# A change to a kernel

A Trainium2 kernel in raw Bass. Each change is traced through the code before it is run; then its result is given, and at the end why.

## The inputs

From the reference program:

~~~python
kernel_name = 'mk_seq_postln_d1_jaxref_r8_812c93'
~~~

The reference program's inputs, by name, type and shape:

~~~text
L0_attn_hidden_states: float32 [4, 256, 256]
L0_attn_W_in: float32 [10304, 256]
L0_attn_conv_w: float32 [6144, 4]
L0_attn_conv_b: float32 [6144]
L0_attn_dt_bias: float32 [64]
L0_attn_A_log: float32 [64]
L0_attn_D: float32 [64]
L0_attn_norm_weight: float32 [4096]
L0_attn_W_out: float32 [256, 4096]
L0_ffn_sim_matrix: float32 [256, 32]
L0_ffn_gates: float32 [32]
L0_ffn_w_q: float32 [32, 64, 256]
L0_ffn_w_k: float32 [32, 64, 256]
L0_ffn_w_v: float32 [32, 64, 256]
L0_ffn_o_weights: float32 [32, 64, 256]
~~~

## The kernel

This version passes the check below. Parts that the changes do not touch are left out, as marked.

~~~python
from contextlib import ExitStack
import concourse.bass as bass
from concourse import mybir
F32 = mybir.dt.float32
F32R = mybir.dt.float32r
BF16 = mybir.dt.bfloat16
ALU = mybir.AluOpType
ACT = mybir.ActivationFunctionType
AX_X = mybir.AxisListType.X
P = 128
BATCH, SEQ, DM = 4, 256, 256
TOK = BATCH * SEQ
NTT = TOK // P
KT = DM // P
HEADS, HD, NSTATE, GROUPS = 64, 64, 128, 8
HG = HEADS // GROUPS
PAIRS = HG // 2
GCH = HG * HD
XT = GCH // P
CONV_T = XT + 2
NT = CONV_T + XT
TAPS = 4
BLK = 3 * P
NPART = 3
HALF = TOK // 2
EPS = 1e-5
EXPERTS, EH = 32, 64
QUART = 4
EHQ = EH // QUART
TOPK = EXPERTS // 2
NEG = -3.4028234663852886e38
CONV_U = 2 * CONV_T
GATE_U = 2 * XT
UNITS = CONV_U + GATE_U
QS = BATCH * PAIRS
BESIDE = [
    [("u", 0), ("x0", 1), ("u", 1)], [("x1", 1), ("u", 2)], [("s", 1), ("u", 3)], [("u", 4)],
    [("x0", 2), ("u", 5)], [("x1", 2), ("u", 6)], [("s", 2), ("u", 7)], [("q", 0), ("oa", 0)],
    [("ob", 0), ("x0", 3)], [("x1", 3), ("u", 8)], [("s", 3), ("u", 9)], [("q", 1), ("oa", 1)],
    [("ob", 1)], [("u", 10)], [("u", 11)], [("q", 2), ("oa", 2)],
]
MISC = ([("x0", 0), ("x1", 0), ("s", 0)]
        + [use for step in BESIDE for use in step if use[0] not in ("u", "ob")] + [("q", 3), ("oa", 3)])
MISCS = len(MISC)
MISC_AT = {use: i for i, use in enumerate(MISC)}
DT_STEPS, CS_STEPS, LN2 = 3, 29, 47
LN1, V_SEQ, V_NORM, V_EXP, V_ROUTE = 19, 28, 29, 46, 50
CONSTS = 15
def kernel_body(nc, xT, x_rows, w_in, w_dt, conv_wb, dt_bias, a_log, d_norm,
                          w_out, sim, gates, w_v, w_o, out):
    with ExitStack() as ctx:
        def sb(name, shape, dt=F32):
            return ctx.enter_context(nc.sbuf_tensor(name, shape, dt))
        def sem(name):
            return ctx.enter_context(nc.semaphore(name))
        cs_l_dram = nc.dram_tensor("cs_l_dram", (BATCH, NPART, HEADS, BLK), BF16, kind="Internal").ap()
        cs_s_dram = nc.dram_tensor("cs_s_dram", (BATCH, NPART, HEADS, SEQ), BF16, kind="Internal").ap()
# ... lines 58 to 65 left out
        cs_l = [sb(f"cs_l{k}", [2 * NPART, HG, BLK], BF16) for k in range(2)]
        cs_s = [sb(f"cs_s{k}", [2 * NPART, HG, SEQ], BF16) for k in range(2)]
        mix = [sb(f"mix{k}", [P, 2, BLK]) for k in range(2)]
        score = [sb(f"score{k}", [P, BLK]) for k in range(2)]
        y = [sb(f"y{k}", [P, XT, SEQ]) for k in range(2)]
        squares = sb("squares", [P, XT, SEQ])
        sq_half = sb("sq_half", [P, 2, SEQ])
        sq_sum = sb("sq_sum", [P, SEQ])
        wo_raw = sb("wo_raw", [P, XT, DM])
        wo_nw = sb("wo_nw", [P, XT, DM])
        acc = sb("acc", [P, NTT, DM])
        res = sb("res", [P, NTT, DM])
        dt_tok = sb("dt_tok", [P, NTT, HEADS])
        ident = sb("ident", [P, P])
        mask = sb("mask", [P, BLK])
        ones = sb("ones", [P, P])
        taps_of = [sb(f"taps{k}", [P, CONV_T, TAPS + 1]) for k in range(2)]
        dnw = [sb(f"dnw{k}", [P, 2, XT]) for k in range(2)]
# ... lines 84 to 104 left out
        def head_rows(t, k, w=TOK):
            return t[0:HEADS, k * TOK:k * TOK + w]
# ... lines 107 to 117 left out
        NB = EHQ * QUART * BATCH
# ... lines 119 to 123 left out
        def bank(name):
            return ctx.enter_context(nc.psum_tensor(name, [P, 512], F32))
        proj = [bank("proj0"), bank("proj1")]
        lmat = ctx.enter_context(nc.psum_tensor("lmat", [P, 2, 512], F32))
# ... lines 128 to 140 left out
        consts = sem("consts")
# ... lines 142 to 149 left out
        proj_ready = sem("proj_ready")
        tap_done = sem("tap_done")
        conv_done = sem("conv_done")
        gate_done = sem("gate_done")
        silu_done = sem("silu_done")
        misc_ready = sem("misc_ready")
        misc_free = sem("misc_free")
        l_ready = sem("l_ready")
        relu_done = sem("relu_done")
        exp_done = sem("exp_done")
        mix_done = sem("mix_done")
        y_ready = sem("y_ready")
        y_free = sem("y_free")
        gated = sem("gated")
        sq_done = sem("sq_done")
# ... lines 165 to 176 left out
        def misc_no(g, kind, b):
            return g * MISCS + MISC_AT[(kind, b)]
        def misc_bank(kind, b):
            return misc[MISC_AT[(kind, b)] % 2]
        def conv_tile(k, j):
            return conv[k][:, j * TOK:(j + 1) * TOK]
        block = ctx.enter_context(nc.Block())
        @block.sync
        def _(sp):
# ... lines 186 to 188 left out
            sp.dma_start(alog[:, :], a_log).then_inc(small_loaded, 16)
            sp.dma_start(w_raw[:, 0:NT * KT * P], w_in[0]).then_inc(w_loaded, 16)
            for k in range(2):
                sp.dma_start(taps_of[k][:, :, :], conv_wb[k]).then_inc(taps_loaded[k], 16)
            sp.dma_start(dnw[0][:, :, :], d_norm[0]).then_inc(dnw_loaded[0], 16)
            sp.dma_start(simw[:, :, :], sim).then_inc(small_loaded, 16)
            sp.dma_start(sig[:, :], gates).then_inc(small_loaded, 16)
# ... lines 196 to 203 left out
            sp.wait_ge(cs_stored, 2 * 16 * BATCH)
            sp.wait_ge(consts, CONSTS)
            def load_cs(g, b):
                h = slice(HG * g, HG * g + HG) if isinstance(g, int) else bass.ds(HG * g, HG)
                sp.dma_start(cs_l[b % 2][0:NPART, :, :], cs_l_dram[b, :, h, :]).then_inc(cs_loaded[b % 2], 16)
                sp.dma_start(cs_s[b % 2][NPART:2 * NPART, :, :], cs_s_dram[b, :, h, :]) \
                    .then_inc(cs_loaded[b % 2], 16)
            load_cs(0, 0)
            load_cs(0, 1)
            def step(g, k, weights, next_group):
                if weights:
                    sp.wait_ge(conv_done, CONV_U * (g + 1))
                    sp.dma_start(taps_of[k][:, :, :], conv_wb[g + 2]).then_inc(taps_loaded[k], 16)
                    sp.wait_ge(w_lo_done, 2 * g + 4)
                    sp.dma_start(w_raw[:, 0:NT * KT * P], w_in[g + 2]).then_inc(w_loaded, 16)
                if next_group:
                    sp.wait_ge(gated, 1 + BATCH * g)
                    sp.dma_start(dnw[1 - k][:, :, :], d_norm[g + 1]).then_inc(dnw_loaded[1 - k], 16)
                    sp.wait_ge(wo_scaled, g + 1)
                    sp.dma_start(wo_raw[:, :, :], w_out[g + 1]).then_inc(wo_loaded, 16)
                for b in range(BATCH):
                    if not next_group and b >= 2:
                        continue
                    sp.wait_ge(l_ready, QS * g + PAIRS * (b + 1))
                    if b < 2:
                        load_cs(g, b + 2)
                    else:
                        load_cs(g + 1, b - 2)
            with sp.Fori(0, (GROUPS - 2) // 2) as i:
                step(2 * i, 0, True, True)
                step(2 * i + 1, 1, True, True)
            step(GROUPS - 2, 0, False, True)
            sp.wait_ge(gated, 1 + BATCH * (GROUPS - 1))
            for q in range(QUART):
                sp.dma_start(wv_sb[32 * q:32 * q + 32], w_v[:, EHQ * q:EHQ * (q + 1), :]).then_inc(experts_loaded, 16)
# ... lines 239 to 248 left out
        def _(pe):
            def unit(n, u):
                j, half = (u // 2, u % 2) if u < CONV_U else \
                    (CONV_T + (u - CONV_U) % XT, (u - CONV_U) // XT)
                if u == 0:
                    pe.wait_ge(w_lo_done, 2 * n + 1)
                if u == CONV_U:
                    pe.wait_ge(w_lo_done, 2 * n + 2)
                if u in (0, 1):
                    if not (isinstance(n, int) and n == 0):
                        pe.wait_ge(gate_done, GATE_U * n - 1 + u)
                elif u < CONV_U + 2:
                    pe.wait_ge(conv_done, CONV_U * n + u - 1)
                else:
                    pe.wait_ge(gate_done, GATE_U * n + u - CONV_U - 1)
                parts = [(w, x, k) for k in range(KT) for w, x in ((w_hi, x_hi), (w_hi, x_lo), (w_lo, x_hi))]
                for i, (w, x, k) in enumerate(parts):
                    mm = pe.matmul(proj[u % 2][:, :], lhsT=w[:, j, k, :],
                                   rhs=x[:, k, half * HALF:(half + 1) * HALF],
                                   start=(i == 0), stop=(i == len(parts) - 1))
                mm.then_inc(proj_ready, 1)
            def misc_wait(g, kind, b):
                pe.wait_ge(misc_free, misc_no(g, kind, b) + 1)
            def turn(g, k, b, c):
                if b == 0 and c == 0:
                    pe.wait_ge(silu_done, 3 * g + 3)
                misc_wait(g, f"x{c}", b)
                for j in range(XT):
                    mm = pe.transpose(misc_bank(f"x{c}", b)[:, j * P:(j + 1) * P],
                                      conv_tile(k, j)[:, b * SEQ + c * P:b * SEQ + (c + 1) * P], ident[:, :])
                mm.then_inc(misc_ready, 1)
            def scores(g, k, b):
                misc_wait(g, "s", b)
                bt, ct = conv_tile(k, XT), conv_tile(k, XT + 1)
                t0 = b * SEQ
                pe.matmul(misc_bank("s", b)[:, 0:SEQ], lhsT=bt[:, t0:t0 + P], rhs=ct[:, t0:t0 + SEQ],
                          start=True, stop=True)
                pe.matmul(misc_bank("s", b)[:, SEQ:BLK], lhsT=bt[:, t0 + P:t0 + SEQ],
                          rhs=ct[:, t0 + P:t0 + SEQ], start=True, stop=True).then_inc(misc_ready, 1)
            def differences(g, q):
                b, p = q // PAIRS, q % PAIRS
                if p == 0:
                    pe.wait_ge(cs_loaded[b % 2], 32 * (2 * g + b // 2 + 1))
                pe.wait_ge(mix_done, QS * g + q + 1)
                for i in range(2):
                    h = 2 * p + i
                    pe.matmul(lmat[:, i, 0:SEQ], lhsT=cs_s[b % 2][:, h, 0:P],
                              rhs=cs_l[b % 2][:, h, 0:SEQ], start=True, stop=True)
                    mm = pe.matmul(lmat[:, i, SEQ:BLK], lhsT=cs_s[b % 2][:, h, P:SEQ],
                                   rhs=cs_l[b % 2][:, h, SEQ:BLK], start=True, stop=True)
                mm.then_inc(l_ready, 1)
            def mixed(g, q):
                b, p = q // PAIRS, q % PAIRS
                pe.wait_ge(mix_done, QS * g + q + 2)
                pe.wait_ge(y_free, QS * g + q + 1)
                yp = yps[q % 2]
                for i in range(2):
                    ch = slice((2 * p + i) * HD, (2 * p + i + 1) * HD)
                    pe.matmul(yp[i * HD:(i + 1) * HD, P:SEQ], lhsT=xdt[b % 2][:, 1, ch],
                              rhs=mix[q % 2][:, i, SEQ:BLK], start=True, stop=False,
                              skip_group_check=True)
                for i in range(2):
                    ch = slice((2 * p + i) * HD, (2 * p + i + 1) * HD)
                    mm = pe.matmul(yp[i * HD:(i + 1) * HD, 0:SEQ], lhsT=xdt[b % 2][:, 0, ch],
                                   rhs=mix[q % 2][:, i, 0:SEQ], start=False, stop=True,
                                   skip_group_check=True)
                mm.then_inc(y_ready, 1)
            def sum_squares(g, b):
                misc_wait(g, "q", b)
                pe.wait_ge(sqsum_done, BATCH * g + b + 1)
                for t in range(2):
                    mm = pe.matmul(misc_bank("q", b)[:, t:t + 1], lhsT=sq_sum[:, t * P:(t + 1) * P],
                                   rhs=ones[:, 0:1], start=True, stop=True)
                mm.then_inc(misc_ready, 1)
            def project_out(g, b, t):
                if t == 0:
                    misc_wait(g, "oa", b)
                    if b == 0:
                        pe.wait_ge(wo_scaled, g + 1)
                for j in range(XT):
                    mm = pe.matmul(misc_bank("oa", b)[:, t * DM:(t + 1) * DM],
                                   lhsT=y[b % 2][:, j, t * P:(t + 1) * P], rhs=wo_nw[:, j, :],
                                   start=(j == 0), stop=(j == XT - 1))
                if t == 1:
                    mm.then_inc(misc_ready, 1)
            def open_group(g, k):
                turn(g, k, 0, 0)
                turn(g, k, 0, 1)
                scores(g, k, 0)
                differences(g, 0)
            def step(g, k, project):
                for q in range(QS):
                    if q >= 1:
                        differences(g, q)
                        mixed(g, q - 1)
                    for what, i in BESIDE[q]:
                        if what == "u":
                            if project:
                                unit(g + 1, i)
                        elif what in ("x0", "x1"):
                            turn(g, k, i, int(what[1]))
                        elif what == "s":
                            scores(g, k, i)
                        elif what == "q":
                            sum_squares(g, i)
                        else:
                            project_out(g, i, ("oa", "ob").index(what))
                if project:
                    unit(g + 1, CONV_U)
                project_out(g, BATCH - 2, 1)
                mixed(g, QS - 1)
                if project:
                    unit(g + 1, CONV_U + 1)
                if project:
                    for u in range(CONV_U + 2, CONV_U + 6):
                        unit(g + 1, u)
                sum_squares(g, BATCH - 1)
                project_out(g, BATCH - 1, 0)
                if project:
                    unit(g + 1, CONV_U + 6)
                project_out(g, BATCH - 1, 1)
                if project:
                    unit(g + 1, CONV_U + 7)
                    open_group(g + 1, 1 - k)
            pe.wait_ge(x_lo_done, 1)
            pe.wait_ge(small_loaded, 16 * 5)
            for half in range(2):
                for k in range(KT):
                    mm = pe.matmul(proj[half][0:HEADS, :], lhsT=wdt[:, k, :],
                                   rhs=x_raw[:, k, half * HALF:(half + 1) * HALF],
                                   start=(k == 0), stop=(k == KT - 1))
                mm.then_inc(dt_ps, 1)
            pe.wait_ge(consts, CONSTS)
            pe.wait_ge(v_step, DT_STEPS)
            for t in range(NTT):
# ... lines 384 to 436 left out
            for b in range(BATCH):
# ... lines 438 to 445 left out
                if b == 1:
                    pe.wait_ge(tail_v, V_ROUTE + 3)
                    for bb in range(BATCH):
                        for k in range(KT):
                            mm = pe.transpose(lmat[0:EH, bb // 2, (bb % 2) * DM + k * P:(bb % 2) * DM + (k + 1) * P],
                                              woT[:, k, :, bb], ident[:, :])
                    mm.then_inc(wo_turned, 1)
            pe.wait_ge(tail_v, V_ROUTE + 4)
            for t in range(NTT):
# ... lines 455 to 458 left out
                pe.matmul(yps[t % 2][:, 0:DM], lhsT=comb[:, b, (t % 2) * P:(t % 2 + 1) * P],
                          rhs=wo_b[:, b, :], start=True, stop=True).then_inc(tail_pe, 1)
        @block.scalar
        def _(act):
            def split_hi(n, part):
                lo, hi = (0, CONV_T) if part == 0 else (CONV_T, NT)
                act.wait_ge(w_loaded, 16 * n + 16)
                if not (isinstance(n, int) and n == 0):
                    act.wait_ge(proj_ready, UNITS * n - (GATE_U if part == 0 else 0))
                act.activation(w_hi[:, lo:hi, :, :].rearrange("p t k c -> p (t k c)"),
                               w_raw[:, lo * KT * P:hi * KT * P], ACT.Copy).then_inc(w_hi_done, 1)
            def first_tap(n, k, u, loads):
                j, half = u // 2, u % 2
                if u == 0 and not (isinstance(n, int) and n < 1):
                    act.wait_ge(gated, 1 + BATCH * (n - 1))
                if u == 0:
                    act.wait_ge(taps_loaded[k], 16 * (loads + 1))
                act.wait_ge(proj_ready, UNITS * n + u + 1)
                act.activation(conv_tile(k, j)[:, half * HALF:(half + 1) * HALF], proj[u % 2][:, :], ACT.Identity,
                               bias=taps_of[k][:, j, TAPS:TAPS + 1],
                               scale=taps_of[k][:, j, TAPS - 1:TAPS]).then_inc(tap_done, 1)
            def silu(n, k, i):
                act.wait_ge(conv_done, CONV_U * n + 4 * (i + 1))
                v = conv[k][:, 2 * i * TOK:2 * (i + 1) * TOK]
                act.activation(v, v, ACT.Silu).then_inc(silu_done, 1)
            def gate_unit(n, u):
                half, j = u // XT, u % XT
                if j == 0:
                    if not (isinstance(n, int) and n == 0):
                        act.wait_ge(gated, 1 + BATCH * (n - 1) + 2 * half + 2)
                    elif half == 0:
                        act.wait_ge(cs_stored, 2 * 16 * BATCH)
                act.wait_ge(proj_ready, UNITS * n + CONV_U + u + 1)
                act.activation(gate[:, j * TOK + half * HALF:j * TOK + (half + 1) * HALF],
                               proj[u % 2][:, :], ACT.Silu).then_inc(gate_done, 1)
            def silus_and_gates(n, k, last):
                gate_unit(n, 0)
                gate_unit(n, 1)
                silu(n, k, 0)
                gate_unit(n, 2)
                gate_unit(n, 3)
                silu(n, k, 1)
                if last is not None:
                    square(*last)
                gate_unit(n, 4)
                gate_unit(n, 5)
                silu(n, k, 2)
                gate_unit(n, 6)
                gate_unit(n, 7)
            def square(g, b):
                act.wait_ge(gated, 1 + BATCH * g + b + 1)
                act.activation(squares[:, :, :], y[b % 2][:, :, :], ACT.Square).then_inc(sq_done, 1)
            def step(turn, k, project, split):
                g = 2 * turn + k
                def first_taps(q):
                    for what, u in BESIDE[q]:
                        if what == "u" and project:
                            first_tap(g + 1, 1 - k, u, turn + k)
                for q in range(QS):
                    b, p = q // PAIRS, q % PAIRS
                    if q >= 1:
                        first_taps(q - 1)
                    act.wait_ge(l_ready, QS * g + q + 1)
                    diag = lmat[:, :, 0:BLK].rearrange("p i (c l) -> p i c l", c=3)[:, :, 0:3:2, :]
                    act.activation(diag, diag, ACT.Relu).then_inc(relu_done, 1)
                    act.wait_ge(relu_done, QS * g + q + 1)
                    act.activation(lmat[:, :, 0:BLK], lmat[:, :, 0:BLK], ACT.Exp, scale=-1.0).then_inc(exp_done, 1)
                    if p == 1 and b >= 1:
                        square(g, b - 1)
                first_taps(QS - 1)
                if split:
                    split_hi(g + 2, 0)
                if project:
                    silus_and_gates(g + 1, 1 - k, (g, BATCH - 1))
                else:
                    square(g, BATCH - 1)
                if split:
                    split_hi(g + 2, 1)
            act.wait_ge(x_loaded, 16)
            act.activation(x_hi[:, :, :], x_raw, ACT.Copy).then_inc(x_hi_done, 1)
            split_hi(0, 0)
# ... lines 540 to 550 left out
            act.activation(sp_abs, sp_abs, ACT.Ln, bias=1.0).then_inc(a_step, 1)
            act.activation(simsq[:, :, :], simw[:, :, :], ACT.Square).then_inc(a_step, 1)
            act.activation(sig[:, :], sig[:, :], ACT.Sigmoid).then_inc(a_step, 1)
            for u in range(CONV_U):
                first_tap(0, 0, u, 0)
            silus_and_gates(0, 0, None)
            split_hi(1, 0)
            split_hi(1, 1)
            with act.Fori(0, (GROUPS - 2) // 2) as i:
                step(i, 0, True, True)
                step(i, 1, True, True)
            step(GROUPS // 2 - 1, 0, True, False)
            step(GROUPS // 2 - 1, 1, False, False)
            for b in range(BATCH):
                act.wait_ge(tail_pe, b + 1)
                act.activation(x1T[:, :, b * SEQ:(b + 1) * SEQ],
                               proj[b % 2][:, :].rearrange("p (k t) -> p k t", k=KT), ACT.Copy).then_inc(tail_a, 1)
            act.wait_ge(tail_v, V_EXP)
            act.activation(small[:, 9, :], small[:, 8, :], ACT.Exp).then_inc(a_step, 1)
# ... lines 570 to 572 left out
            for b in range(BATCH):
                act.wait_ge(tail_pe, 10 + b)
                act.activation(comb[:, b, :], proj[b % 2][0:EH, 0:SEQ], ACT.Copy).then_inc(tail_a, 1)
        @block.vector
        def _(dve):
            steps = [0]
            def chain(ins):
                steps[0] += 1
                ins.then_inc(v_step, 1)
                dve.wait_ge(v_step, steps[0])
            def taps(n, k, u):
                j, half = u // 2, u % 2
                dve.wait_ge(tap_done, CONV_U * n + u + 1)
                src = proj[u % 2][:, :].rearrange("p (b t) -> p b t", t=SEQ)
                dst = conv_tile(k, j)[:, half * HALF:(half + 1) * HALF].rearrange("p (b t) -> p b t", t=SEQ)
                for s in range(1, TAPS):
                    ins = dve.scalar_tensor_tensor(
                        out=dst[:, :, s:SEQ], in0=src[:, :, 0:SEQ - s], scalar=taps_of[k][:, j, TAPS - 1 - s:TAPS - s],
                        in1=dst[:, :, s:SEQ], op0=ALU.mult, op1=ALU.add)
                    if s < TAPS - 1:
                        ins.then_inc(tap_step, 1)
                        dve.wait_ge(tap_step, (TAPS - 2) * (CONV_U * n + u) + s)
                    else:
                        ins.then_inc(conv_done, 1)
            def take_x(g, b, c):
                dve.wait_ge(misc_ready, misc_no(g, f"x{c}", b) + 1)
                src = misc_bank(f"x{c}", b)[:, :].rearrange("p (h c) -> p h c", h=HG)
                h0 = bass.ds(HG * g, HG) if not isinstance(g, int) else slice(HG * g, HG * g + HG)
                dts = dt_tok[:, 2 * b + c, h0].unsqueeze(2).to_broadcast([P, HG, HD])
                dve.tensor_tensor(xdt[b % 2][:, c, :].rearrange("p (h c) -> p h c", h=HG), src, dts,
                                  ALU.mult).then_inc(misc_free, 1)
            def take_score(g, b):
                dve.wait_ge(misc_ready, misc_no(g, "s", b) + 1)
                dve.tensor_tensor(score[b % 2][:, :], misc_bank("s", b)[:, 0:BLK], mask[:, :],
                                  ALU.mult).then_inc(misc_free, 1)
            def mixing(g, q):
                b = q // PAIRS
                if q % PAIRS == 0:
                    dve.wait_ge(misc_free, misc_no(g, "s", b) + 3)
                dve.wait_ge(exp_done, QS * g + q + 1)
                dve.tensor_tensor(mix[q % 2][:, :, :], lmat[:, :, 0:BLK],
                                  score[b % 2][:, :].unsqueeze(1).to_broadcast([P, 2, BLK]),
                                  ALU.mult).then_inc(mix_done, 1)
            def take_y(g, k, q):
                b, p = q // PAIRS, q % PAIRS
                dve.wait_ge(y_ready, QS * g + q + 1)
                ins = dve.scalar_tensor_tensor(
                    out=y[b % 2][:, p, :], in0=conv_tile(k, p)[:, b * SEQ:(b + 1) * SEQ], scalar=dnw[k][:, 0, p:p + 1],
                    in1=yps[q % 2][:, 0:SEQ], op0=ALU.mult, op1=ALU.add)
                ins.then_inc(y_free, 1)
            def take_var(g, b):
                dve.wait_ge(misc_ready, misc_no(g, "q", b) + 1)
                dve.tensor_scalar(var[b % 2][:, :], misc_bank("q", b)[:, 0:2], 1.0 / GCH, EPS,
                                  ALU.mult, ALU.add).then_inc(misc_free, 1)
            def take_out(g, b):
                dve.wait_ge(misc_ready, misc_no(g, "oa", b) + 1)
                dve.wait_ge(rstd_done, BATCH * g + b + 1)
                dve.wait_ge(acc_done, BATCH * g + b + 1)
                for t in range(2):
                    a = acc[:, 2 * b + t, :]
                    ins = dve.scalar_tensor_tensor(out=a, in0=misc_bank("oa", b)[:, t * DM:(t + 1) * DM],
                                                   scalar=rstd[b % 2][:, t:t + 1], in1=a,
                                                   op0=ALU.mult, op1=ALU.add)
                    ins.then_inc(acc_done if t == 0 else misc_free, 1)
            def step(turn, k, project):
                g = 2 * turn + k
                dve.wait_ge(dnw_loaded[k], 16 * (turn + 1))
                def all_taps(q):
                    for what, u in BESIDE[q]:
                        if what == "u" and project:
                            taps(g + 1, 1 - k, u)
                def take(q):
                    for what, b in BESIDE[q]:
                        if what in ("x0", "x1"):
                            take_x(g, b, int(what[1]))
                        elif what == "s":
                            take_score(g, b)
                        elif what == "q":
                            take_var(g, b)
                        elif what == "ob":
                            take_out(g, b)
                for q in range(QS):
                    if q >= 1:
                        all_taps(q - 1)
                    mixing(g, q)
                    if q >= 1:
                        take_y(g, k, q - 1)
                        take(q - 1)
                all_taps(QS - 1)
                take(QS - 1)
                take_y(g, k, QS - 1)
                take_out(g, BATCH - 2)
                take_var(g, BATCH - 1)
                take_out(g, BATCH - 1)
                if project:
                    open_group(g + 1)
            def open_group(g):
                take_x(g, 0, 0)
                take_x(g, 0, 1)
                take_score(g, 0)
            dve.memset(acc[:, :, :], 0.0).then_inc(acc_done, BATCH)
            dve.memset(mean_w[:, :], 1.0 / SEQ).then_inc(misc_free, 2)
            dve.memset(mhalf[:, :], -0.5).then_inc(mix_done, 1)
            dve.memset(top[:, :, :], 0.0).then_inc(y_free, 2)
            dve.wait_ge(a_step, 2)
            dve.wait_ge(small_loaded, 16 * 5)
            for half in range(2):
# ... lines 680 to 683 left out
            chain(dve.tensor_scalar(abar, dt_T, neg_a[:, :], None, ALU.mult))
            dve.wait_ge(consts, CONSTS)
            for t in range(NTT):
                cols = slice(t * P, (t + 1) * P)
# ... lines 688 to 722 left out
            def tail(ins, wait=True):
                tv[0] += 1
                ins.then_inc(tail_v, 1)
                if wait:
                    dve.wait_ge(tail_v, tv[0])
# ... lines 728 to 801 left out
            for t in range(NTT):
                dve.tensor_scalar(x2[:, t, :], x2[:, t, :], bna[:, t, 0:1], lnr[:, t:t + 1],
                                  ALU.subtract, ALU.mult).then_inc(normed, 1)
        @block.gpsimd
        def _(pool):
            def split_lo(n, part):
                lo, hi = (0, CONV_T) if part == 0 else (CONV_T, NT)
                pool.wait_ge(w_hi_done, 2 * n + 1 + part)
                pool.tensor_tensor(w_lo[:, lo:hi, :, :].rearrange("p t k c -> p (t k c)"),
                                   w_raw[:, lo * KT * P:hi * KT * P],
                                   w_hi[:, lo:hi, :, :].rearrange("p t k c -> p (t k c)").bitcast(F32),
                                   ALU.subtract).then_inc(w_lo_done, 1)
            def scale_out_weights(g, k, loads):
                pool.wait_ge(dnw_loaded[k], 16 * (loads + 1))
                pool.wait_ge(wo_loaded, 16 * g + 16)
                pool.tensor_tensor(wo_nw[:, :, :], wo_raw[:, :, :],
                                   dnw[k][:, 1, :].unsqueeze(2).to_broadcast([P, XT, DM]),
                                   ALU.mult).then_inc(wo_scaled, 1)
            def gate_y(g, b):
                pool.wait_ge(y_free, QS * g + PAIRS * (b + 1) + 2)
                if b % 2 == 0:
                    pool.wait_ge(gate_done, GATE_U * g + XT * (b // 2 + 1))
                gv = gate[:, :].rearrange("p (j t) -> p j t", j=XT)[:, :, b * SEQ:(b + 1) * SEQ]
                pool.tensor_tensor(y[b % 2][:, :, :], y[b % 2][:, :, :], gv, ALU.mult).then_inc(gated, 1)
                pool.wait_ge(sq_done, BATCH * g + b + 1)
                pool.tensor_tensor(sq_half[:, :, :], squares[:, 0:2, :], squares[:, 2:4, :], ALU.add) \
                    .then_inc(pool_step, 1)
                pool.wait_ge(pool_step, BATCH * g + b + 1)
                pool.tensor_tensor(sq_sum[:, :], sq_half[:, 0, :], sq_half[:, 1, :], ALU.add).then_inc(sqsum_done, 1)
            def root(g, b):
                pool.wait_ge(misc_free, misc_no(g, "q", b) + 3)
                pool.tensor_tensor(rstd[b % 2][:, :], var[b % 2][:, :], mhalf[:, 0:2], ALU.pow) \
                    .then_inc(rstd_done, 1)
            def step(turn, k, split, next_group):
                g = 2 * turn + k
                for b in range(BATCH):
                    gate_y(g, b)
                    if b == BATCH - 1 and split:
                        split_lo(g + 2, 0)
                    root(g, b)
                if split:
                    split_lo(g + 2, 1)
                if next_group:
                    pool.wait_ge(misc_ready, misc_no(g, "oa", BATCH - 1) + 1)
                    scale_out_weights(g + 1, 1 - k, turn + k)
            pool.memset(ident[:, :], 0.0).then_inc(consts, 1)
            pool.memset(mask[:, :], 1.0).then_inc(consts, 1)
            pool.memset(ones[:, :], 1.0).then_inc(consts, 1)
            pool.memset(quarter[:, :], 0.0).then_inc(consts, 1)
            for k in range(2):
                pool.memset(cs_l[k][:, :, :], 1.0).then_inc(consts, 1)
                pool.memset(cs_s[k][:, :, :], 1.0).then_inc(consts, 1)
            pool.wait_ge(consts, 8)
            pool.affine_select(out=ident[:, :], in_=ident[:, :], compare_op=ALU.not_equal, fill=1.0,
                               base=0, pattern=[[-1, P]], channel_multiplier=1).then_inc(consts, 1)
            for c0 in (0, SEQ):
                pool.affine_select(out=mask[:, c0:c0 + P], in_=mask[:, c0:c0 + P], compare_op=ALU.is_ge, fill=0.0,
                                   base=0, pattern=[[1, P]], channel_multiplier=-1).then_inc(consts, 1)
            for q in range(QUART):
                pool.wait_ge(consts, 11 + q)
                pool.memset(quarter[32 * q:32 * q + 32, q:q + 1], 1.0).then_inc(consts, 1)
            pool.wait_ge(consts, CONSTS)
            pool.wait_ge(x_hi_done, 1)
            pool.tensor_tensor(x_lo[:, :, :], x_raw, x_hi[:, :, :].bitcast(F32), ALU.subtract) \
# ... lines 866 to 869 left out
            scale_out_weights(0, 0, 0)
            pool.memset(small[:, :, :], 0.0).then_inc(gated, 1)
            split_lo(1, 0)
            split_lo(1, 1)
            with pool.Fori(0, (GROUPS - 2) // 2) as i:
                step(i, 0, True, True)
                step(i, 1, True, True)
# ... lines 877 to 887 left out
def kernel(L0_attn_hidden_states, L0_attn_W_in, L0_attn_conv_w, L0_attn_conv_b, L0_attn_dt_bias, L0_attn_A_log,
# ... lines 889 to 897 left out
    def by_group(a, tiles):
        return a.reshape(GROUPS, tiles, P, *a.shape[1:])
    w_all = np.concatenate([by_group(x_w, XT), by_group(b_w, 1), by_group(c_w, 1), by_group(z_w, XT)], axis=1)
    w_all = w_all.reshape(GROUPS, NT, P, KT, P).transpose(0, 4, 1, 3, 2).reshape(GROUPS, P, NT * KT * P)
    taps = np.concatenate([np.asarray(L0_attn_conv_w), np.asarray(L0_attn_conv_b)[:, None]], axis=1)
# ... lines 903 to 905 left out
    arrays = {
# ... lines 907 to 916 left out
        "gates": np.tile(np.asarray(L0_ffn_gates).reshape(1, EXPERTS), (BATCH, 1)),
# ... lines 918 to 922 left out
    for name, a in arrays.items():
        arrays[name] = a = np.ascontiguousarray(a)
        args.append(nc.dram_tensor(name, a.shape, mybir.dt.from_np(a.dtype), kind="ExternalInput").ap())
    out = nc.dram_tensor("out", (BATCH, SEQ, DM), F32, kind="ExternalOutput").ap()
# ... lines 927 to 930 left out
~~~

## The check

Each version is built for the chip and then run in the instruction-level simulator with its race detector on. The run must end, and the outputs must be finite and agree with the reference within bounds. A version can fail by a data race, a semaphore race, a deadlock, NaN or inf, wrong values, a read of memory that it has not written, or a refusal by the build. The simulator fills memory that was never written with NaN and refuses most reads of bytes that still belong to an earlier tile.

## Change 1, to the kernel above

~~~diff
--- before.py
+++ after.py
@@ -34,18 +34,21 @@
 UNITS = CONV_U + GATE_U
 QS = BATCH * PAIRS
 BESIDE = [
-    [("u", 0), ("x0", 1), ("u", 1)], [("x1", 1), ("u", 2)], [("s", 1), ("u", 3)], [("u", 4)],
-    [("x0", 2), ("u", 5)], [("x1", 2), ("u", 6)], [("s", 2), ("u", 7)], [("q", 0), ("oa", 0)],
-    [("ob", 0), ("x0", 3)], [("x1", 3), ("u", 8)], [("s", 3), ("u", 9)], [("q", 1), ("oa", 1)],
-    [("ob", 1)], [("u", 10)], [("u", 11)], [("q", 2), ("oa", 2)],
+    [("x0", 1), ("u", 0)], [("x1", 1), ("u", 1)], [("s", 1), ("u", 2)], [("u", 3)],
+    [("x0", 2), ("u", 4)], [("x1", 2)], [("s", 2), ("u", 5)], [("u", 6), ("q", 0)],
+    [("x0", 3), ("u", 7)], [("x1", 3)], [("s", 3), ("u", 8)], [("oa", 0), ("ob", 0)],
+    [("u", 9), ("q", 1)], [("oa", 1), ("ob", 1)], [("q", 2)], [("oa", 2)],
 ]
+Y_BUF = [0, 1, 2, 0]
+SPLIT_T = 5
+BIG = 1e30
 MISC = ([("x0", 0), ("x1", 0), ("s", 0)]
         + [use for step in BESIDE for use in step if use[0] not in ("u", "ob")] + [("q", 3), ("oa", 3)])
 MISCS = len(MISC)
 MISC_AT = {use: i for i, use in enumerate(MISC)}
 DT_STEPS, CS_STEPS, LN2 = 3, 29, 47
 LN1, V_SEQ, V_NORM, V_EXP, V_ROUTE = 19, 28, 29, 46, 50
-CONSTS = 15
+CONSTS = 14
 def kernel_body(nc, xT, x_rows, w_in, w_dt, conv_wb, dt_bias, a_log, d_norm,
                           w_out, sim, gates, w_v, w_o, out):
     with ExitStack() as ctx:
@@ -67,7 +70,7 @@
         cs_s = [sb(f"cs_s{k}", [2 * NPART, HG, SEQ], BF16) for k in range(2)]
         mix = [sb(f"mix{k}", [P, 2, BLK]) for k in range(2)]
         score = [sb(f"score{k}", [P, BLK]) for k in range(2)]
-        y = [sb(f"y{k}", [P, XT, SEQ]) for k in range(2)]
+        y = [sb(f"y{k}", [P, XT, SEQ]) for k in range(3)]
         squares = sb("squares", [P, XT, SEQ])
         sq_half = sb("sq_half", [P, 2, SEQ])
         sq_sum = sb("sq_sum", [P, SEQ])
@@ -77,7 +80,8 @@
         res = sb("res", [P, NTT, DM])
         dt_tok = sb("dt_tok", [P, NTT, HEADS])
         ident = sb("ident", [P, P])
-        mask = sb("mask", [P, BLK])
+        ident_b = sb("ident_b", [P, P], BF16)
+        above = sb("above", [P, P], BF16)
         ones = sb("ones", [P, P])
         taps_of = [sb(f"taps{k}", [P, CONV_T, TAPS + 1]) for k in range(2)]
         dnw = [sb(f"dnw{k}", [P, 2, XT]) for k in range(2)]
@@ -155,7 +159,6 @@
         misc_ready = sem("misc_ready")
         misc_free = sem("misc_free")
         l_ready = sem("l_ready")
-        relu_done = sem("relu_done")
         exp_done = sem("exp_done")
         mix_done = sem("mix_done")
         y_ready = sem("y_ready")
@@ -178,6 +181,8 @@
             return g * MISCS + MISC_AT[(kind, b)]
         def misc_bank(kind, b):
             return misc[MISC_AT[(kind, b)] % 2]
+        def unit_bank(u):
+            return lmat[:, u - 2 * SPLIT_T, :] if 2 * SPLIT_T <= u < CONV_U else proj[u % 2][:, :]
         def conv_tile(k, j):
             return conv[k][:, j * TOK:(j + 1) * TOK]
         block = ctx.enter_context(nc.Block())
@@ -252,18 +257,23 @@
                     (CONV_T + (u - CONV_U) % XT, (u - CONV_U) // XT)
                 if u == 0:
                     pe.wait_ge(w_lo_done, 2 * n + 1)
-                if u == CONV_U:
+                if u == 2 * SPLIT_T:
                     pe.wait_ge(w_lo_done, 2 * n + 2)
                 if u in (0, 1):
                     if not (isinstance(n, int) and n == 0):
                         pe.wait_ge(gate_done, GATE_U * n - 1 + u)
+                elif u < 2 * SPLIT_T:
+                    pe.wait_ge(conv_done, CONV_U * n + u - 1)
+                elif u < CONV_U:
+                    if not (isinstance(n, int) and n == 0):
+                        pe.wait_ge(mix_done, QS * n + 1)
                 elif u < CONV_U + 2:
-                    pe.wait_ge(conv_done, CONV_U * n + u - 1)
+                    pe.wait_ge(conv_done, CONV_U * n + u - CONV_U + 2 * SPLIT_T - 1)
                 else:
                     pe.wait_ge(gate_done, GATE_U * n + u - CONV_U - 1)
                 parts = [(w, x, k) for k in range(KT) for w, x in ((w_hi, x_hi), (w_hi, x_lo), (w_lo, x_hi))]
                 for i, (w, x, k) in enumerate(parts):
-                    mm = pe.matmul(proj[u % 2][:, :], lhsT=w[:, j, k, :],
+                    mm = pe.matmul(unit_bank(u), lhsT=w[:, j, k, :],
                                    rhs=x[:, k, half * HALF:(half + 1) * HALF],
                                    start=(i == 0), stop=(i == len(parts) - 1))
                 mm.then_inc(proj_ready, 1)
@@ -292,10 +302,14 @@
                 pe.wait_ge(mix_done, QS * g + q + 1)
                 for i in range(2):
                     h = 2 * p + i
-                    pe.matmul(lmat[:, i, 0:SEQ], lhsT=cs_s[b % 2][:, h, 0:P],
-                              rhs=cs_l[b % 2][:, h, 0:SEQ], start=True, stop=True)
+                    diag = lmat[:, i, 0:BLK].rearrange("p (c l) -> p c l", c=3)[:, 0:3:2, :]
+                    pe.matmul(diag, lhsT=ident_b[:, :], rhs=above[:, :].unsqueeze(1).to_broadcast([P, 2, P]),
+                              start=True, stop=False, skip_group_check=True)
+                    pe.matmul(lmat[:, i, 0:SEQ], lhsT=cs_s[b % 2][:, h, 0:P], rhs=cs_l[b % 2][:, h, 0:SEQ],
+                              start=False, stop=False, skip_group_check=True)
                     mm = pe.matmul(lmat[:, i, SEQ:BLK], lhsT=cs_s[b % 2][:, h, P:SEQ],
-                                   rhs=cs_l[b % 2][:, h, SEQ:BLK], start=True, stop=True)
+                                   rhs=cs_l[b % 2][:, h, SEQ:BLK], start=False, stop=True,
+                                   skip_group_check=True)
                 mm.then_inc(l_ready, 1)
             def mixed(g, q):
                 b, p = q // PAIRS, q % PAIRS
@@ -327,7 +341,7 @@
                         pe.wait_ge(wo_scaled, g + 1)
                 for j in range(XT):
                     mm = pe.matmul(misc_bank("oa", b)[:, t * DM:(t + 1) * DM],
-                                   lhsT=y[b % 2][:, j, t * P:(t + 1) * P], rhs=wo_nw[:, j, :],
+                                   lhsT=y[Y_BUF[b]][:, j, t * P:(t + 1) * P], rhs=wo_nw[:, j, :],
                                    start=(j == 0), stop=(j == XT - 1))
                 if t == 1:
                     mm.then_inc(misc_ready, 1)
@@ -353,22 +367,20 @@
                             sum_squares(g, i)
                         else:
                             project_out(g, i, ("oa", "ob").index(what))
-                if project:
-                    unit(g + 1, CONV_U)
+                def units(first, count):
+                    if project:
+                        for u in range(first, first + count):
+                            unit(g + 1, u)
                 project_out(g, BATCH - 2, 1)
                 mixed(g, QS - 1)
+                units(2 * SPLIT_T, 6)
+                sum_squares(g, BATCH - 1)
+                units(2 * SPLIT_T + 6, 1)
+                project_out(g, BATCH - 1, 0)
+                units(2 * SPLIT_T + 7, 1)
+                project_out(g, BATCH - 1, 1)
+                units(2 * SPLIT_T + 8, 2)
                 if project:
-                    unit(g + 1, CONV_U + 1)
-                if project:
-                    for u in range(CONV_U + 2, CONV_U + 6):
-                        unit(g + 1, u)
-                sum_squares(g, BATCH - 1)
-                project_out(g, BATCH - 1, 0)
-                if project:
-                    unit(g + 1, CONV_U + 6)
-                project_out(g, BATCH - 1, 1)
-                if project:
-                    unit(g + 1, CONV_U + 7)
                     open_group(g + 1, 1 - k)
             pe.wait_ge(x_lo_done, 1)
             pe.wait_ge(small_loaded, 16 * 5)
@@ -461,10 +473,10 @@
         @block.scalar
         def _(act):
             def split_hi(n, part):
-                lo, hi = (0, CONV_T) if part == 0 else (CONV_T, NT)
+                lo, hi = (0, SPLIT_T) if part == 0 else (SPLIT_T, NT)
                 act.wait_ge(w_loaded, 16 * n + 16)
                 if not (isinstance(n, int) and n == 0):
-                    act.wait_ge(proj_ready, UNITS * n - (GATE_U if part == 0 else 0))
+                    act.wait_ge(proj_ready, UNITS * n - (UNITS - 2 * SPLIT_T if part == 0 else 0))
                 act.activation(w_hi[:, lo:hi, :, :].rearrange("p t k c -> p (t k c)"),
                                w_raw[:, lo * KT * P:hi * KT * P], ACT.Copy).then_inc(w_hi_done, 1)
             def first_tap(n, k, u, loads):
@@ -474,7 +486,7 @@
                 if u == 0:
                     act.wait_ge(taps_loaded[k], 16 * (loads + 1))
                 act.wait_ge(proj_ready, UNITS * n + u + 1)
-                act.activation(conv_tile(k, j)[:, half * HALF:(half + 1) * HALF], proj[u % 2][:, :], ACT.Identity,
+                act.activation(conv_tile(k, j)[:, half * HALF:(half + 1) * HALF], unit_bank(u), ACT.Identity,
                                bias=taps_of[k][:, j, TAPS:TAPS + 1],
                                scale=taps_of[k][:, j, TAPS - 1:TAPS]).then_inc(tap_done, 1)
             def silu(n, k, i):
@@ -507,7 +519,7 @@
                 gate_unit(n, 7)
             def square(g, b):
                 act.wait_ge(gated, 1 + BATCH * g + b + 1)
-                act.activation(squares[:, :, :], y[b % 2][:, :, :], ACT.Square).then_inc(sq_done, 1)
+                act.activation(squares[:, :, :], y[Y_BUF[b]][:, :, :], ACT.Square).then_inc(sq_done, 1)
             def step(turn, k, project, split):
                 g = 2 * turn + k
                 def first_taps(q):
@@ -519,21 +531,20 @@
                     if q >= 1:
                         first_taps(q - 1)
                     act.wait_ge(l_ready, QS * g + q + 1)
-                    diag = lmat[:, :, 0:BLK].rearrange("p i (c l) -> p i c l", c=3)[:, :, 0:3:2, :]
-                    act.activation(diag, diag, ACT.Relu).then_inc(relu_done, 1)
-                    act.wait_ge(relu_done, QS * g + q + 1)
                     act.activation(lmat[:, :, 0:BLK], lmat[:, :, 0:BLK], ACT.Exp, scale=-1.0).then_inc(exp_done, 1)
                     if p == 1 and b >= 1:
                         square(g, b - 1)
+                    if q == 5 and project:
+                        split_hi(g + 1, 1)
+                    if q == 14 and split:
+                        split_hi(g + 2, 0)
                 first_taps(QS - 1)
-                if split:
-                    split_hi(g + 2, 0)
                 if project:
+                    for u in range(2 * SPLIT_T, CONV_U):
+                        first_tap(g + 1, 1 - k, u, turn + k)
                     silus_and_gates(g + 1, 1 - k, (g, BATCH - 1))
                 else:
                     square(g, BATCH - 1)
-                if split:
-                    split_hi(g + 2, 1)
             act.wait_ge(x_loaded, 16)
             act.activation(x_hi[:, :, :], x_raw, ACT.Copy).then_inc(x_hi_done, 1)
             split_hi(0, 0)
@@ -555,7 +566,6 @@
                 first_tap(0, 0, u, 0)
             silus_and_gates(0, 0, None)
             split_hi(1, 0)
-            split_hi(1, 1)
             with act.Fori(0, (GROUPS - 2) // 2) as i:
                 step(i, 0, True, True)
                 step(i, 1, True, True)
@@ -583,7 +593,7 @@
             def taps(n, k, u):
                 j, half = u // 2, u % 2
                 dve.wait_ge(tap_done, CONV_U * n + u + 1)
-                src = proj[u % 2][:, :].rearrange("p (b t) -> p b t", t=SEQ)
+                src = unit_bank(u).rearrange("p (b t) -> p b t", t=SEQ)
                 dst = conv_tile(k, j)[:, half * HALF:(half + 1) * HALF].rearrange("p (b t) -> p b t", t=SEQ)
                 for s in range(1, TAPS):
                     ins = dve.scalar_tensor_tensor(
@@ -603,8 +613,7 @@
                                   ALU.mult).then_inc(misc_free, 1)
             def take_score(g, b):
                 dve.wait_ge(misc_ready, misc_no(g, "s", b) + 1)
-                dve.tensor_tensor(score[b % 2][:, :], misc_bank("s", b)[:, 0:BLK], mask[:, :],
-                                  ALU.mult).then_inc(misc_free, 1)
+                dve.tensor_copy(score[b % 2][:, :], misc_bank("s", b)[:, 0:BLK]).then_inc(misc_free, 1)
             def mixing(g, q):
                 b = q // PAIRS
                 if q % PAIRS == 0:
@@ -617,7 +626,7 @@
                 b, p = q // PAIRS, q % PAIRS
                 dve.wait_ge(y_ready, QS * g + q + 1)
                 ins = dve.scalar_tensor_tensor(
-                    out=y[b % 2][:, p, :], in0=conv_tile(k, p)[:, b * SEQ:(b + 1) * SEQ], scalar=dnw[k][:, 0, p:p + 1],
+                    out=y[Y_BUF[b]][:, p, :], in0=conv_tile(k, p)[:, b * SEQ:(b + 1) * SEQ], scalar=dnw[k][:, 0, p:p + 1],
                     in1=yps[q % 2][:, 0:SEQ], op0=ALU.mult, op1=ALU.add)
                 ins.then_inc(y_free, 1)
             def take_var(g, b):
@@ -652,15 +661,17 @@
                         elif what == "ob":
                             take_out(g, b)
                 for q in range(QS):
-                    if q >= 1:
-                        all_taps(q - 1)
                     mixing(g, q)
                     if q >= 1:
                         take_y(g, k, q - 1)
                         take(q - 1)
+                        all_taps(q - 1)
                 all_taps(QS - 1)
                 take(QS - 1)
                 take_y(g, k, QS - 1)
+                if project:
+                    for u in range(2 * SPLIT_T, CONV_U):
+                        taps(g + 1, 1 - k, u)
                 take_out(g, BATCH - 2)
                 take_var(g, BATCH - 1)
                 take_out(g, BATCH - 1)
@@ -673,6 +684,8 @@
             dve.memset(acc[:, :, :], 0.0).then_inc(acc_done, BATCH)
             dve.memset(mean_w[:, :], 1.0 / SEQ).then_inc(misc_free, 2)
             dve.memset(mhalf[:, :], -0.5).then_inc(mix_done, 1)
+            dve.wait_ge(consts, CONSTS)
+            dve.tensor_copy(ident_b[:, :], ident[:, :])
             dve.memset(top[:, :, :], 0.0).then_inc(y_free, 2)
             dve.wait_ge(a_step, 2)
             dve.wait_ge(small_loaded, 16 * 5)
@@ -805,7 +818,7 @@
         @block.gpsimd
         def _(pool):
             def split_lo(n, part):
-                lo, hi = (0, CONV_T) if part == 0 else (CONV_T, NT)
+                lo, hi = (0, SPLIT_T) if part == 0 else (SPLIT_T, NT)
                 pool.wait_ge(w_hi_done, 2 * n + 1 + part)
                 pool.tensor_tensor(w_lo[:, lo:hi, :, :].rearrange("p t k c -> p (t k c)"),
                                    w_raw[:, lo * KT * P:hi * KT * P],
@@ -822,7 +835,7 @@
                 if b % 2 == 0:
                     pool.wait_ge(gate_done, GATE_U * g + XT * (b // 2 + 1))
                 gv = gate[:, :].rearrange("p (j t) -> p j t", j=XT)[:, :, b * SEQ:(b + 1) * SEQ]
-                pool.tensor_tensor(y[b % 2][:, :, :], y[b % 2][:, :, :], gv, ALU.mult).then_inc(gated, 1)
+                pool.tensor_tensor(y[Y_BUF[b]][:, :, :], y[Y_BUF[b]][:, :, :], gv, ALU.mult).then_inc(gated, 1)
                 pool.wait_ge(sq_done, BATCH * g + b + 1)
                 pool.tensor_tensor(sq_half[:, :, :], squares[:, 0:2, :], squares[:, 2:4, :], ALU.add) \
                     .then_inc(pool_step, 1)
@@ -836,16 +849,16 @@
                 g = 2 * turn + k
                 for b in range(BATCH):
                     gate_y(g, b)
-                    if b == BATCH - 1 and split:
+                    root(g, b)
+                    if b == 0 and not (k == 1 and not next_group):
+                        split_lo(g + 1, 1)
+                    if b == BATCH - 2 and split:
                         split_lo(g + 2, 0)
-                    root(g, b)
-                if split:
-                    split_lo(g + 2, 1)
                 if next_group:
                     pool.wait_ge(misc_ready, misc_no(g, "oa", BATCH - 1) + 1)
                     scale_out_weights(g + 1, 1 - k, turn + k)
             pool.memset(ident[:, :], 0.0).then_inc(consts, 1)
-            pool.memset(mask[:, :], 1.0).then_inc(consts, 1)
+            pool.memset(above[:, :], BIG).then_inc(consts, 1)
             pool.memset(ones[:, :], 1.0).then_inc(consts, 1)
             pool.memset(quarter[:, :], 0.0).then_inc(consts, 1)
             for k in range(2):
@@ -854,11 +867,10 @@
             pool.wait_ge(consts, 8)
             pool.affine_select(out=ident[:, :], in_=ident[:, :], compare_op=ALU.not_equal, fill=1.0,
                                base=0, pattern=[[-1, P]], channel_multiplier=1).then_inc(consts, 1)
-            for c0 in (0, SEQ):
-                pool.affine_select(out=mask[:, c0:c0 + P], in_=mask[:, c0:c0 + P], compare_op=ALU.is_ge, fill=0.0,
-                                   base=0, pattern=[[1, P]], channel_multiplier=-1).then_inc(consts, 1)
+            pool.affine_select(out=above[:, :], in_=above[:, :], compare_op=ALU.is_gt, fill=0.0,
+                               base=0, pattern=[[-1, P]], channel_multiplier=1).then_inc(consts, 1)
             for q in range(QUART):
-                pool.wait_ge(consts, 11 + q)
+                pool.wait_ge(consts, 10 + q)
                 pool.memset(quarter[32 * q:32 * q + 32, q:q + 1], 1.0).then_inc(consts, 1)
             pool.wait_ge(consts, CONSTS)
             pool.wait_ge(x_hi_done, 1)
@@ -870,7 +882,6 @@
             scale_out_weights(0, 0, 0)
             pool.memset(small[:, :, :], 0.0).then_inc(gated, 1)
             split_lo(1, 0)
-            split_lo(1, 1)
             with pool.Fori(0, (GROUPS - 2) // 2) as i:
                 step(i, 0, True, True)
                 step(i, 1, True, True)
~~~

### Trace

1. The diff in order.
- `BESIDE` is re-dealt: units 0..9 only, `oa`/`ob` later. `Y_BUF`, `SPLIT_T = 5` and `BIG` are new, and `CONSTS` becomes 14.
- `y` grows to three buffers. `mask` goes; `ident_b` and `above` (BF16) arrive; `relu_done` goes.
- `unit_bank` puts units 10 and 11 into `lmat`.
- PE `unit` waits are rewritten. `differences` adds a BIG matmul per bank. `project_out` uses `Y_BUF`. The end of PE `step` is regrouped.
- ACT: `split_hi` splits at tile 5, Relu is gone, and `split_hi(g+1, 1)` runs at q=5 and `split_hi(g+2, 0)` at q=14. The startup `split_hi(1, 1)` is gone.
- DVE: `take_score` is a copy, taps move behind `take`, units 10 and 11 come after `take_y(15)`, and `ident_b` is copied at start.
- Pool: `split_lo` splits at tile 5, `root` moves forward, `split_lo(g+1, 1)` runs after `root(g, 0)`, and `split_lo(g+2, 0)` runs at b=2. The startup `split_lo(1, 1)` is gone. The constants are rebuilt.
- The sync block has no hunk.

2. Constants. Four memsets plus four for `cs_l`/`cs_s` give 8. The `ident` select gives 9 and the `above` select 10. The quarter writes wait 10..13 and end at 14, which equals `CONSTS`. Pool waits on nothing from DVE before that, so the new early `dve.wait_ge(consts, CONSTS)` is met.

3. Is `ident_b` visible to PE? The copy carries no increment. PE waits `v_step >= DT_STEPS`, and `chain` raises that on later DVE instructions. The Trainium skill's page "TensorE: Matmul & The Clock Gate" calls VectorE's queue strict FIFO, and a chain of later, awaited DVE instructions lies between. The copy is done before `differences(0, 0)`.

4. Values in `lmat`. `above` keeps BIG where p - l > 0, exactly the region that `mask` zeroed. The diagonal view covers columns 0:128 and 256:384. The Trainium skill's page "PSUM — Partial Sum Buffer" says that a first matmul clears the bits of the whole bank, so the following `start=False` matmuls add on the diagonal blocks and overwrite columns 128:256. Exp of -1e30 is 0, and a finite score times 0 is 0. The values are as intended and finite.

5. Units 10 and 11 in `lmat`. `unit(n, 10)` waits `mix_done >= 16n + 1`. The initial 1 plus 16 mixings per group makes that the end of `mixing(n-1, 15)`. `differences(n, 0)` comes after `turn`, which waits `silu_done >= 3n + 3`, and `silu(n, k, 2)` waits `conv_done >= 12n + 12`. So both banks are read out before being overwritten. For n=0 any earlier use of `lmat` in startup would be in lines left out and cannot be judged.

6. `proj` banks. `unit(n, 12)` waits `conv_done >= 12n + 9`, which is taps of unit 8 on `proj[0]`. `unit(n, 13)` waits 12n + 10, unit 9 on `proj[1]`. Unit 14 waits `gate_done >= 8n + 1`. All match the bank users.

7. The misc order. The list is x0,x1,s of batch 0; x0,x1,s of 1; x0,x1,s of 2; q0; x0,x1,s of 3; oa0; q1; oa1; q2; oa2; q3; oa3: 20 entries, even, so parity holds across groups. The PE order and the DVE freeing order agree with it.

8. The third `y` buffer. `Y_BUF[3]` is 0. `take_y(g, 12)` follows `mixed(g, 12)`, which PE issues at q=13, after `project_out(g, 0, 0)` and `(g, 0, 1)` at q=11. The reads of `y[0]` precede the overwrite. Space changes by +4096 - 1536 + 512 = 3072 bytes per partition; the total cannot be formed from the printed lines.

9. DVE taps after `take`. At PE q=2, `unit(1, 2)` needs taps of unit 0, which run in DVE trip q=1. That trip needs `differences(0, 1)`, `mixed(0, 0)` and `BESIDE[0]`, all issued by then. At q=12, unit 9 needs taps of unit 7 (step 8, DVE trip 9), also behind PE. No cycle here.

10. Who raises `w_lo_done` to 4, and when? `split_lo(0, 0)` and `split_lo(0, 1)` sit in lines left out, but `unit(0, 10)` needs exactly their two increments. The printed startup then has only `split_lo(1, 0)`, giving 3. The fourth is `split_lo(g + 1, 1)` in Pool `step(0, 0)`, placed behind `gate_y(0, 0)` and `root(0, 0)`.

11. Who needs the value 4? The sync block, in `step` with g=0: `sp.wait_ge(w_lo_done, 2 * g + 4)`. Before the change the startup `split_lo(1, 1)` met it. After that wait come the `dnw` and `wo_raw` loads, and only then the loop with `sp.wait_ge(l_ready, 4)` and `load_cs(0, 2)`. Until Pool makes the fourth increment, `load_cs(0, 2)` is not issued.

12. What does Pool need first? `root(0, 0)` waits `misc_free >= misc_no(0, "q", 0) + 3`. `MISC_AT[("q", 0)]` is 9, so the wait is for 12: the initial 2 plus ten frees, the tenth being `take_var(0, 0)`. `("q", 0)` lies in `BESIDE[7]`. DVE calls `take(7)` in trip q=8, after `mixing(0, 8)`.

13. What does `mixing(0, 8)` need? `exp_done >= 9`. ACT raises the ninth after `act.wait_ge(l_ready, 9)`. PE raises `l_ready` to 9 in `differences(0, 8)`, where b=2 and p=0: `pe.wait_ge(cs_loaded[0], 32 * (0 + 1 + 1))`, that is 64. Only `load_cs(0, 0)` has added to `cs_loaded[0]`, giving 32, since `load_cs(0, 1)` adds to the other semaphore. The missing 32 come from `load_cs(0, 2)`.

14. Can any link be met another way? `split_hi(1, 1)` at ACT q=5 is reached and supplies `w_hi_done` 4, but Pool is not yet at `split_lo(1, 1)`. `sum_squares(0, 0)` at PE q=7 is also reached: square(0, 0) runs at ACT q=5 and Pool produces `sq_sum`. The sync engine runs its waits in program order, so it cannot pass the `w_lo_done` wait to issue `load_cs(0, 2)`. The chain closes: SP waits on Pool, Pool on DVE's `take_var`, DVE on ACT's exp, ACT on PE, and PE on SP's load.

15. Remaining places. `split_hi(g+2, 0)` at q=14 waits `proj_ready >= 20(g+1) + 10`, and unit 9 is at PE step 12, so that link alone is harmless. `split_hi(g+1, 1)` waits `proj_ready >= 20(g+1)`, all units of group g, so `w_hi` is not overwritten early.

16. Weighing. Data ordering, PSUM bits and values hold in the printed lines. The wait cycle in group 0 at q=8 holds on every schedule, with no dependence on timing. Nothing certain comes before it. The forecast is that the run stops with SP at `w_lo_done >= 4`, Pool at `misc_free >= 12`, DVE at `exp_done >= 9`, ACT at `l_ready >= 9` and PE at `cs_loaded[0] >= 64`.

Verdict before the run: it deadlocks (chance of passing: 4 in 100).

### Result

The version deadlocked.

~~~text
DeadlockException: Deadlock detected!
simulate(): machine quiescent with 9 timeline(s) still parked — deadlock:
  Core 0: PL waits for DVE, DVE waits for ACT, ACT waits for PE, PE waits for SP, SP waits for PL.
  The program has branches, so an instruction said to be still to come may never run.
  Core 0: PL is stuck at I-4854 (TensorTensor, kernel.py:846): misc_free (Sem129) is 11 and must be >= 12. DVE I-3480 (TensorTensor, kernel.py:612) adds 1 on each pass of its loop, and DVE is stuck in that loop at I-3656; 76 more instructions would add to it.
  Core 0: DVE is stuck at I-3656 (TensorTensor, kernel.py:622): exp_done (Sem131) is 8 and must be >= 9. ACT I-2735 (Activation, kernel.py:534) adds 1 on each pass of its loop, and ACT is stuck in that loop at I-2820; 63 more instructions would add to it.
  Core 0: ACT is stuck at I-2820 (Activation, kernel.py:534): l_ready (Sem130) is 8 and must be >= 9. PE I-553 (Matmult, kernel.py:310) adds 1 on each pass of its loop, and PE is stuck in that loop at I-760; 62 more instructions would add to it.
  Core 0: PE is stuck at I-760 (RegisterAlu, just before kernel.py:306): cs_loaded0 (Sem109) is 32 and must be >= 64. SP I-139 (DMACopy, kernel.py:213) would add 16, but comes 9 instructions after I-5126, where SP is stuck; 13 more 
~~~

## Trying a fix

Steps 10 to 14 found this ring: SP, parked before the load at kernel.py:213, needs `w_lo_done` 4, while PL lacks `misc_free` 12 and PE has `cs_loaded0` 32 of 64. The `w_raw` reload must follow `load_cs(g, 2)` and `load_cs(g, 3)`, keeping its wait.

~~~diff
--- before.py
+++ after.py
@@ -220,6 +220,4 @@
                     sp.wait_ge(conv_done, CONV_U * (g + 1))
                     sp.dma_start(taps_of[k][:, :, :], conv_wb[g + 2]).then_inc(taps_loaded[k], 16)
-                    sp.wait_ge(w_lo_done, 2 * g + 4)
-                    sp.dma_start(w_raw[:, 0:NT * KT * P], w_in[g + 2]).then_inc(w_loaded, 16)
                 if next_group:
                     sp.wait_ge(gated, 1 + BATCH * g)
@@ -235,4 +233,7 @@
                     else:
                         load_cs(g + 1, b - 2)
+                    if b == 1 and weights:
+                        sp.wait_ge(w_lo_done, 2 * g + 4)
+                        sp.dma_start(w_raw[:, 0:NT * KT * P], w_in[g + 2]).then_inc(w_loaded, 16)
             with sp.Fori(0, (GROUPS - 2) // 2) as i:
                 step(2 * i, 0, True, True)
~~~

With both current-group loads issued, PE can pass q=8 and q=12, so `root(g, 0)` and `split_lo(g + 1, 1)` complete and release the reload. ACT first needs the new weights at q=14, which is later, and SP's next load serves the next group. Counts and space are unchanged. The residual risk is a race or deadlock later in the groups or in left-out startup or tail lines, including the `ident_b` copy that has no increment of its own. Chance of passing: 83 in 100.

The patched version passed the check.

The run confirms the patched order: the group 0 cycle is gone and no race or later deadlock showed; it was not run on a chip. The patch cures the fault and gives up no part of the change, since `w_lo_done` reaches `2 * g + 4` only after `l_ready` has reached `16 * g + 9`, past the `16 * g + 8` that `load_cs(g, 3)` waits for. The cause's "must follow `load_cs(g, 2)` and `load_cs(g, 3)`" is too strong: following `load_cs(g, 2)` is enough. The left-out startup and tail lines stay unjudged by reading.

## Why change 1 failed

The deciding rule comes from the code and the message: each queue's waits are met in program order, so a wait holds back every load written behind it, including loads that do not depend on it. Before the change SP had the same order, protected by the startup `split_lo(1, 1)`, which needed no mixing step of group 0. A chip would hang too, as the Trainium skill's page "Debugging Trainium Hangs" lists unsatisfiable semaphore waits as a hang cause.

The trace in hindsight. The forecast was right. Steps 10 to 13 decided it, and step 14 closed the cycle. The printed message is cut off before it names the semaphore SP waits on; it says that SP waits for PL, which fits `w_lo_done`. Step 10 rests on left-out startup calls of `split_lo(0, 0)` and `split_lo(0, 1)`; the result supports its count. Step 5 leaves startup use of `lmat` unjudged and step 8 leaves the space total open. The deadlocked program was built, so the space suffices. The patched version, with the same `lmat` and `y` code, passed in the simulator with its race detector on, so no fault was found in either place.

To carry over. When a producer call is moved to a later place in its engine's program, list the waits now ahead of it on its engine, then follow every waiter on its semaphore, including an unchanged DMA queue whose later loads those same waits need.
